# A change to a kernel

A Trainium2 kernel in raw Bass. Each change is traced through the code before it is run; then its result is given, and at the end why.

## The inputs

From the reference program:

~~~python
kernel_name = 'mk_gnn_resnorm_d2_gnn_r64_92fd05'
~~~

The reference program's inputs, by name, type and shape:

~~~text
x: float32 [100000, 64]
src: int32 [50000]
dst: int32 [50000]
edge_weight: float32 [50000]
L0_gnn_W1: float32 [64, 64]
L0_gnn_W2: float32 [64, 64]
L0_gnn_b1: float32 [1, 64]
L0_gnn_b2: float32 [1, 64]
L1_gnn_W1p: float32 [64, 64]
L1_gnn_b1p: float32 [64]
L1_gnn_W2p: float32 [64, 64]
L1_gnn_b2p: float32 [64]
L1_gnn_W1u: float32 [128, 64]
L1_gnn_b1u: float32 [64]
L1_gnn_W2u: float32 [64, 64]
L1_gnn_b2u: float32 [64]
~~~

## The kernel

This version passes the check below. Parts that the changes do not touch are left out, as marked.

~~~python
import numpy as np
import concourse.bass as bass
from concourse import mybir
from contextlib import ExitStack
F32 = mybir.dt.float32
I32 = mybir.dt.int32
ALU = mybir.AluOpType
ACT = mybir.ActivationFunctionType
AX_X = mybir.AxisListType.X
P = 128
D = 64
WT = 4
G = 8
R = WT + G
CR = P * G
GH = G // 2
M8 = D + 1
PAD = 640
ZR = 32
JOIN = 4
L2_EPS = 1e-12
LN_EPS = 1e-5
SLOPE = 0.2
RSQRT_SEED = 0x5F3759DF
def wait(eng, sem, n):
    if n > 0:
        eng.wait_ge(sem, n)
def lies(count, i, ring):
    return len(range(i, count, ring))
def gnn_kernel(nc, x, src, dst, edge_weight, w1a, w2a, b1a, b2a, w1p, b1p, w2p, b2p, w1u, b1u, w2u, b2u, out):
    N = x.shape[0]
    E = src.shape[0]
    EC = E // P
    ER = E - EC * P
    NWIN = -(-E // (WT * P))
    TILES = NWIN * WT
    assert EC < TILES
    NCH = -(-N // CR)
    TAIL = N - (NCH - 1) * CR
    TG = next(g for g in range(G, 0, -1) if TAIL % g == 0 and TAIL // g <= P)
    TP = TAIL // TG
    STEPS = max(NWIN, NCH)
    EARLY = 28 * WT
    BEFORE_SCATTER = 3
    SPAN = ((1, 2, 3, 4), tuple(b % JOIN + 1 for b in range(WT)))
    JW = sum(SPAN[1])
    table = nc.dram_tensor("table", (3 * N + PAD, D), F32, kind="Internal").ap()
    state = nc.dram_tensor("state", (2 * N + PAD, D), F32, kind="Internal").ap()
    joins = nc.dram_tensor("joins", (NWIN, JW, P, P), F32, kind="Internal").ap()
    table_rows = table[0:3 * N, :].rearrange("(n a) f -> n (a f)", a=3)
    state_rows = state[0:2 * N, :].rearrange("(n a) f -> n a f", a=2)
    def chunk(rows, c):
        at = c * CR
        p, g = (TP, TG) if c == NCH - 1 else (P, G)
        return rows[at:at + p * g], p, g
    def clearing():
        at = 0
        while at < N:
            left = min(N - at, P * ZR)
            p = next(p for p in range(P, 0, -1) if left % p == 0 and left // p <= ZR)
            yield at, p, left // p
            at += left
    ctx = ExitStack()
    with ctx:
        def sb(name, shape, dt=F32, c=ctx):
            return c.enter_context(nc.sbuf_tensor(name, shape, dt))
        def pb(name, c, banks=1):
            return c.enter_context(nc.psum_tensor(name, [P, 512] if banks == 1 else [P, banks, 512], F32))
        def sem(name, c=ctx):
            return c.enter_context(nc.semaphore(name))
        node = [sb("node_src", [P, TILES], I32), sb("node_dst", [P, TILES], I32)]
        ew = sb("ew", [P, TILES])
        key = [sb(f"key{n}", [P, TILES]) for n in range(2)]
        sidx = [sb(f"sidx{n}", [P, TILES], I32) for n in range(2)]
        ident = sb("ident", [P, P])
        wz = sb("wz", [P, P])
        bz = sb("bz", [P, 1])
        bz2 = sb("bz2", [P, 1])
        cenz = sb("cenz", [P, M8])
        cen = sb("cen", [P, 2 * M8])
        wp1 = sb("wp1", [P, P])
        bp1 = sb("bp1", [P, 1])
        wp2 = sb("wp2", [P, P])
        bp2 = sb("bp2", [1, WT * D])
        ones = sb("ones", [1, P])
        wu1 = sb("wu1", [P, D])
        bu1 = sb("bu1", [P, 1])
        wu2 = sb("wu2", [P, P])
        bu2 = sb("bu2", [P, 1])
        weight_loads = []
        for t, w in ((wp1, w1p), (wp2, w2p), (wu2, w2u)):
            weight_loads += [(t[0:D, 0:D], w), (t[D:2 * D, D:2 * D], w)]
        weight_loads += [(wz[0:D, 0:D], w2a), (wz[D:2 * D, D:2 * D], w1a), (wu1[:, :], w1u)]
        for t, b in ((bp1, b1p), (bu1, b1u), (bu2, b2u)):
            for h in range(2):
                weight_loads.append((t[h * D:(h + 1) * D, 0:1], b.rearrange("(f o) -> f o", o=1)))
        weight_loads += [(bz[0:D, 0:1], b2a.rearrange("o f -> f o")), (bz[D:2 * D, 0:1], b1a.rearrange("o f -> f o"))]
        for g in range(WT):
            weight_loads.append((bp2[0:1, g * D:(g + 1) * D], b2p.rearrange("(o f) -> o f", o=1)))
        def first_edges():
            c = ExitStack()
            with c:
                XR, TR, MR = 4, 4, 3
                xg = sb("xg", [P, TILES, D], F32, c)
                xin = [sb(f"xin{s}", [P, G, D], F32, c) for s in range(XR)]
                rows2 = [sb(f"rows2_{s}", [P, G, 2, D], F32, c) for s in range(TR)]
                means = [sb(f"means{s}", [P, G], F32, c) for s in range(2)]
                zeros = sb("zeros", [P, ZR, D], F32, c)
                trash_i = sb("trash_i", [P, WT], I32, c)
                trash = [sb(f"trash{n}", [P, WT], F32, c) for n in range(2)]
                shift = [sb(f"shift{n}", [P, TILES], F32, c) for n in range(2)]
                before = [sb(f"before{n}", [P, TILES], F32, c) for n in range(2)]
                earlier = sb("earlier", [P, WT * P], F32, c)
                weigh = [[sb(f"weigh{n}_{s}", [P, sum(SPAN[n]) * P], F32, c) for s in range(2)] for n in range(2)]
                seen = [sb(f"seen{b}", [P, (b + 1) * P], F32, c) for b in range(WT)]
                ms = [sb(f"ms0_{s}", [P, WT, D], F32, c) for s in range(MR)]
                rowp = [[pb(f"rowp{n}_{s}", c) for s in range(2)] for n in range(2)]
                sums = [pb(f"sums0_{s}", c) for s in range(2)]
                prepared, masks, loaded, loaded2, keyed, padded, shifted = (sem(q) for q in (
                    "prepared", "masks", "loaded", "loaded2", "keyed", "padded", "shifted"))
                weights_in, zeroed, zeroed3 = sem("weights_in"), sem("zeroed"), sem("zeroed3")
                x_in = [sem(f"x_in{s}") for s in range(XR)]
                built = [sem(f"built{s}") for s in range(TR)]
                meaned, centred, copied = sem("meaned"), sem("centred"), sem("copied_x")
                joined = [sem(f"joined{s}") for s in range(2)]
                rows_up, weighed, counted = sem("rows_up0"), sem("weighed0"), sem("counted0")
                gated, indexed, indexed1 = sem("gated0"), sem("indexed0"), sem("indexed1")
                COARSE = EARLY // WT // 4 * 4
                RING = 12
                def arrival(k):
                    if k < COARSE:
                        return k // 4, 16 * WT * 4
                    pair = (k - COARSE) // 2
                    of = min(2, NWIN - COARSE - 2 * pair)
                    return COARSE // 4 + pair % RING, 16 * WT * (2 * (pair // RING) + of)
                gathered = [sem(f"gathered0_{q}") for q in range(COARSE // 4 + RING)]
                summed, taken, scattered = sem("summed0"), sem("taken0"), sem("scattered0")
                assert NWIN >= NCH
                order = [(0, 0)]
                done = 0
                for k in range(1, NWIN):
                    order.append((0, k))
                    while done < NWIN and (done <= k - 2 if k < BEFORE_SCATTER + 2 else done * NWIN <= k * (NWIN + 1)):
                        order.append((1, done))
                        done += 1
                order += [(1, w) for w in range(done, NWIN)]
                turn = {nk: q for q, nk in enumerate(order)}
                def block_of(n, k, b):
                    at = sum(SPAN[n][0:b])
                    return weigh[n][k % 2][:, at * P:(at + SPAN[n][b]) * P]
                with nc.Block() as block:
                    @block.sync
                    def _(sp):
                        def load_x(c):
                            of, p, g = chunk(x, c)
                            wait(sp, centred, c - XR + 1)
                            wait(sp, copied, c - XR + 1)
                            sp.dma_start(xin[c % XR][0:p, 0:g, :], of.rearrange("(g p) f -> p g f", g=g)).then_inc(x_in[c % XR], 16)
                        def store_rows(c):
                            to, p, g = chunk(table_rows[:, D:3 * D], c)
                            sp.wait_ge(centred, c + 1)
                            sp.wait_ge(copied, c + 1)
                            sp.dma_start(to.rearrange("(g p) f -> p g f", g=g),
                                         rows2[c % TR][0:p, 0:g, :, :].rearrange("p g a f -> p g (a f)")).then_inc(built[c % TR], 16)
                        def clear(rows, at, p, g, done):
                            sp.dma_start(rows[at:at + p * g, :].rearrange("(p g) f -> p g f", g=g), zeros[0:p, 0:g, :]).then_inc(done, 16)
                        sp.wait_ge(prepared, 1)
                        sp.dma_start(node[0][:, 0:EC], src[0:EC * P].rearrange("(p t) -> p t", p=P)).then_inc(loaded, 16)
                        if ER:
                            sp.dma_start(node[0][0:ER, EC:EC + 1], src[EC * P:E].rearrange("(p t) -> p t", t=1)).then_inc(loaded, 16)
                        for t, s in ((node[1], dst), (ew, edge_weight)):
                            sp.dma_start(t[:, 0:EC], s[0:EC * P].rearrange("(p t) -> p t", p=P)).then_inc(loaded2, 16)
                            if ER:
                                sp.dma_start(t[0:ER, EC:EC + 1], s[EC * P:E].rearrange("(p t) -> p t", t=1)).then_inc(loaded2, 16)
                        sp.wait_ge(prepared, 2)
                        pad = zeros[:, 0:PAD // P, :].rearrange("p r f -> p (r f)")
                        sp.dma_start(table[3 * N:3 * N + PAD, :].rearrange("(p r) f -> p (r f)", p=P), pad).then_inc(zeroed3, 16)
                        for c0 in range(XR):
                            load_x(c0)
                        for piece in clearing():
                            clear(table_rows[:, 0:D], *piece, zeroed3)
                        sp.dma_start(state[2 * N:2 * N + PAD, :].rearrange("(p r) f -> p (r f)", p=P), pad).then_inc(zeroed, 16)
                        sp.wait_ge(prepared, 3)
                        for to, of in weight_loads:
                            sp.dma_start(to, of).then_inc(weights_in, 16)
                        later = list(clearing())
                        for c0 in range(NCH):
                            store_rows(c0)
                            if c0 + XR < NCH:
                                load_x(c0 + XR)
                            if c0 % 3 == 2 and c0 // 3 < len(later):
                                clear(state_rows[:, 1, :], *later[c0 // 3], zeroed)
                        for piece in later[(NCH - 3) // 3 + 1:]:
                            clear(state_rows[:, 1, :], *piece, zeroed)
                        for s in range(TR):
                            sp.wait_ge(built[s], 16 * lies(NCH, s, TR))
                        sp.wait_ge(zeroed, 16 * (1 + len(later)))
                        sp.wait_ge(weights_in, 16 * len(weight_loads))
                    @block.gpsimd
                    def _(pool):
                        def gather(i):
                            pool.indirect_dma_start(out=xg[:, i, :], out_offset=None, in_=x[:, :],
                                                    in_offset=bass.IndirectOffsetOnAxis(ap=node[0][:, i:i + 1], axis=0),
                                                    ).then_inc(gathered[arrival(i // WT)[0]], 16)
                        def upto(k):
                            return min(EARLY + (TILES - EARLY) * k // (NWIN - 4), TILES)
                        def scatter(k):
                            pool.wait_ge(taken, k + 1)
                            pool.wait_ge(indexed, k + 1)
                            wait(pool, scattered, 16 * WT * k)
                            for b in range(WT):
                                i = k * WT + b
                                pool.indirect_dma_start(out=table[:, :], out_offset=bass.IndirectOffsetOnAxis(ap=sidx[0][:, i:i + 1], axis=0),
                                                        in_=ms[k % MR][:, b, :], in_offset=None, compute_op=ALU.add,
                                                        ).then_inc(scattered, 16)
                        pool.memset(ident[:, :], 0.0).then_inc(masks, 1)
                        pool.memset(earlier[:, :], 1.0).then_inc(masks, 1)
                        pool.wait_ge(masks, 2)
                        pool.affine_select(out=ident[:, :], in_=ident[:, :], compare_op=ALU.not_equal, fill=1.0, base=0,
                                           pattern=[[-1, P]], channel_multiplier=1).then_inc(masks, 1)
                        pool.affine_select(out=earlier[:, (WT - 1) * P:WT * P], in_=earlier[:, (WT - 1) * P:WT * P],
                                           compare_op=ALU.is_gt, fill=0.0, base=0, pattern=[[-1, P]], channel_multiplier=1
                                           ).then_inc(masks, 1)
                        pool.iota(trash_i[:, :], pattern=[[P, WT]], base=0, channel_multiplier=1).then_inc(masks, 1)
                        pool.wait_ge(loaded, 16 * (1 + (ER > 0)))
                        for i in range(EARLY):
                            gather(i)
                        pool.wait_ge(zeroed3, 16 * (1 + len(list(clearing()))))
                        for k in range(NWIN):
                            scatter(k)
                            for i in range(upto(k), upto(k + 1)):
                                gather(i)
                        pool.wait_ge(scattered, 16 * TILES)
                    @block.tensor
                    def _(pe):
                        def spread_rows(n, k):
                            q = turn[n, k]
                            if k >= 2:
                                pe.wait_ge(counted, turn[n, k - 2] + 1)
                            for b in range(WT):
                                i = k * WT + b
                                last = pe.transpose(rowp[n][k % 2][:, b * P:(b + 1) * P], key[n][:, i:i + 1].to_broadcast([P, P]),
                                                    ident[:, :])
                            last.then_inc(rows_up, 1)
                        def join(k):
                            pe.wait_ge(weighed, turn[0, k] + 1)
                            q, landed = arrival(k)
                            pe.wait_ge(gathered[q], landed)
                            wait(pe, taken, k - 1)
                            for a in range(WT):
                                for b in range(a, WT):
                                    last = pe.matmul(sums[k % 2][:, a * D:(a + 1) * D], block_of(0, k, b)[:, a * P:(a + 1) * P],
                                                     xg[:, k * WT + b, :], start=b == a, stop=b == WT - 1)
                            last.then_inc(summed, 1)
                        pe.wait_ge(masks, 5)
                        pe.wait_ge(padded, 2)
                        for n, k in order:
                            spread_rows(n, k)
                            if n == 0 and k >= 1:
                                join(k - 1)
                        join(NWIN - 1)
                    @block.scalar
                    def _(act):
                        def copy_x(c0):
                            act.wait_ge(x_in[c0 % XR], 16 * (c0 // XR + 1))
                            wait(act, built[c0 % TR], 16 * (c0 // TR))
                            act.activation(rows2[c0 % TR][:, :, 0, :], xin[c0 % XR][:, :, :], ACT.Copy).then_inc(copied, 1)
                        def take(k):
                            act.wait_ge(summed, k + 1)
                            wait(act, scattered, 16 * WT * (k - MR + 1))
                            act.activation(ms[k % MR][:, :, :].rearrange("p a f -> p (a f)"), sums[k % 2][:, 0:WT * D],
                                           ACT.Copy).then_inc(taken, 1)
                        def store_join(w):
                            act.wait_ge(weighed, turn[1, w] + 1)
                            act.dma_start(joins[w].rearrange("b p f -> p b f"), weigh[1][w % 2][:, :].rearrange("p (b f) -> p b f", f=P)
                                          ).then_inc(joined[w % 2], 16)
                        for n, k in order:
                            if n == 1:
                                store_join(k)
                                continue
                            if k >= 1:
                                take(k - 1)
                            if k < NCH:
                                copy_x(k)
                        take(NWIN - 1)
                        for s in range(2):
                            act.wait_ge(joined[s], 16 * lies(NWIN, s, 2))
                    @block.vector
                    def _(dve):
                        def build(c0):
                            s = c0 % TR
                            dve.wait_ge(x_in[c0 % XR], 16 * (c0 // XR + 1))
                            wait(dve, centred, c0 - 1)
                            dve.tensor_reduce(means[c0 % 2][:, :], xin[c0 % XR][:, :, :], AX_X, ALU.add).then_inc(meaned, 1)
                            wait(dve, built[s], 16 * (c0 // TR))
                            dve.wait_ge(meaned, c0 + 1)
                            dve.scalar_tensor_tensor(
                                out=rows2[s][:, :, 1, :], in0=means[c0 % 2][:, :].rearrange("p (g o) -> p g o", o=1).to_broadcast([P, G, D]),
                                scalar=-1.0 / D, in1=xin[c0 % XR][:, :, :], op0=ALU.mult, op1=ALU.add).then_inc(centred, 1)
                        def equal_rows(n, k):
                            q = turn[n, k]
                            dve.wait_ge(rows_up, q + 1)
                            if n == 0:
                                wait(dve, summed, k - 1)
                            else:
                                wait(dve, joined[k % 2], 16 * (k // 2))
                            for b in range(WT):
                                i, m = k * WT + b, SPAN[n][b]
                                last = dve.tensor_scalar(block_of(n, k, b), rowp[n][k % 2][:, (b + 1 - m) * P:(b + 1) * P],
                                                         key[n][:, i:i + 1], ew[:, i:i + 1], ALU.is_equal, ALU.mult)
                            last.then_inc(weighed, 1)
                            wait(dve, counted, q)
                            for b in range(WT):
                                i, m = k * WT + b, SPAN[n][b]
                                last = dve.scalar_tensor_tensor(
                                    out=seen[b][:, 0:m * P], in0=rowp[n][k % 2][:, (b + 1 - m) * P:(b + 1) * P],
                                    scalar=key[n][:, i:i + 1], in1=earlier[:, (WT - m) * P:WT * P], op0=ALU.is_equal, op1=ALU.mult,
                                    accum_out=before[n][:, i:i + 1])
                            last.then_inc(counted, 1)
                        def scatter_rows(k):
                            at = slice(k * WT, (k + 1) * WT)
                            dve.wait_ge(counted, turn[0, k] + 1)
                            dve.scalar_tensor_tensor(out=shift[0][:, at], in0=before[0][:, at], scalar=0.0, in1=shift[0][:, at],
                                                     op0=ALU.is_equal, op1=ALU.mult).then_inc(gated, 1)
                            dve.wait_ge(gated, k + 1)
                            dve.tensor_tensor(sidx[0][:, at], shift[0][:, at], trash[0][:, :], ALU.add).then_inc(indexed, 1)
                        def per_tile(t):
                            return t[:, :].rearrange("p (k b) -> p k b", b=WT)
                        for t in node:
                            dve.memset(t[:, EC:TILES], 0)
                        dve.memset(ew[:, EC:TILES], 0.0).then_inc(prepared, 1)
                        dve.memset(zeros[:, :, :], 0.0).then_inc(prepared, 1)
                        for t in (wp1, wp2, wu2, wz):
                            dve.memset(t[:, :], 0.0)
                        dve.memset(ones[:, :], 1.0)
                        dve.memset(cen[:, :], 0.0).then_inc(prepared, 1)
                        dve.memset(key[0][:, EC:TILES], 3.0 * N)
                        dve.memset(key[1][:, EC:TILES], 2.0 * N + 1).then_inc(keyed, 1)
                        dve.wait_ge(masks, 5)
                        dve.tensor_scalar(trash[0][:, :], trash_i[:, :], 3.0 * N + 1, None, ALU.add)
                        dve.tensor_scalar(trash[1][:, :], trash_i[:, :], 2.0 * N + 2, None, ALU.add).then_inc(keyed, 1)
                        dve.wait_ge(prepared, 3)
                        for h in range(2):
                            r, c0 = slice(h * D, (h + 1) * D), h * M8
                            dve.tensor_scalar(cen[r, c0:c0 + D], ident[r, h * D:(h + 1) * D], 1.0 / D, None, ALU.subtract)
                            dve.memset(cen[r, c0 + D:c0 + M8], D ** -0.5)
                            dve.tensor_scalar(cenz[r, 0:D], ident[r, h * D:(h + 1) * D], 1.0 / D, None, ALU.subtract)
                            dve.memset(cenz[r, D:M8], D ** -0.5)
                        dve.wait_ge(loaded, 16 * (1 + (ER > 0)))
                        dve.wait_ge(loaded2, 32 * (1 + (ER > 0)))
                        dve.wait_ge(keyed, 2)
                        for n, scale, first in ((0, 3.0, 0.0), (1, 2.0, 1.0)):
                            last = dve.tensor_scalar(key[n][:, 0:EC], node[1 - n][:, 0:EC], scale, first, ALU.mult, ALU.add)
                            if ER:
                                last = dve.tensor_scalar(key[n][0:ER, EC:EC + 1], node[1 - n][0:ER, EC:EC + 1], scale, first, ALU.mult, ALU.add)
                            last.then_inc(padded, 1)
                        dve.wait_ge(padded, 2)
                        for n in range(2):
                            dve.tensor_tensor(per_tile(shift[n]), per_tile(key[n]),
                                              trash[n][:, :].rearrange("p (o b) -> p o b", o=1).to_broadcast([P, NWIN, WT]),
                                              ALU.subtract).then_inc(shifted, 1)
                        dve.wait_ge(shifted, 2)
                        for n, k in order:
                            equal_rows(n, k)
                            if n == 0:
                                scatter_rows(k)
                                if k < NCH:
                                    build(k)
                        dve.wait_ge(weights_in, 16 * len(weight_loads))
                        dve.tensor_scalar(bz2[:, :], bz[:, :], SLOPE, None, ALU.mult)
                        dve.wait_ge(counted, len(order))
                        dve.scalar_tensor_tensor(out=shift[1][:, :], in0=before[1][:, :], scalar=0.0, in1=shift[1][:, :],
                                                 op0=ALU.is_equal, op1=ALU.mult).then_inc(indexed1, 1)
                        dve.wait_ge(indexed1, 1)
                        dve.tensor_tensor(per_tile(sidx[1]), per_tile(shift[1]),
                                          trash[1][:, :].rearrange("p (o b) -> p o b", o=1).to_broadcast([P, NWIN, WT]),
                                          ALU.add).then_inc(indexed1, 1)
        def second_edges():
            c = ExitStack()
            with c:
                SB, SY, SW, SM = 6, 4, 3, 3
                box = [sb(f"box{s}", [P, R, 3, D], F32, c) for s in range(SB)]
                y = [sb(f"y{s}", [P, R, D], F32, c) for s in range(SY)]
                turned_s = [sb(f"turned_s{q}", [P, 4 * P], F32, c) for q in range(3)]
                leaky = [[sb(f"leaky{s}_{q}", [P, 4 * P], F32, c) for q in range(3)] for s in range(2)]
                sq_o = sb("sq_o", [P, R, M8], F32, c)
                sq_y = sb("sq_y", [P, R, D], F32, c)
                v2 = [sb(f"v2_{s}", [P, 2, R], F32, c) for s in range(2)]
                root = [sb(f"root{s}", [P, 2, R], F32, c) for s in range(2)]
                mid = [sb(f"mid{m}", [P, 2, R], F32, c) for m in range(4)]
                weigh = [sb(f"weigh_in{s}", [P, JW * P], F32, c) for s in range(SW)]
                nt_s = sb("nt_s", [P, 2 * P], F32, c)
                g1 = sb("g1", [P, 2 * P], F32, c)
                g2 = [sb(f"g2_{s}", [P, WT * D], F32, c) for s in range(2)]
                ms = [sb(f"ms1_{s}", [P, WT, D], F32, c) for s in range(SM)]
                turned_p = [pb(f"turned_p{s}", c) for s in range(2)]
                z_p = [pb(f"z_p{s}", c) for s in range(2)]
                o_p = pb("o_p", c, 2)
                ffn = pb("ffn", c)
                ffo = pb("ffo", c)
                gathered = [sem(f"gathered1_{s}") for s in range(SB)]
                loaded = [sem(f"loaded1_{s}") for s in range(SB)]
                joined = [sem(f"joined1_{s}") for s in range(SW)]
                stored = [sem(f"stored1_{s}") for s in range(SY)]
                HALVES = WT // JOIN
                scattered = [sem(f"scattered1_{h}") for h in range(HALVES)]
                multiplied, turned, turned_in, z_up, sloped, leaked, o_up = (sem(f"{q}1") for q in (
                    "multiplied", "turned", "turned_in", "z_up", "sloped", "leaked", "o_up"))
                squared, summed_o, squared_y, summed_y, guarded, chain, scaled, added, normed = (sem(f"{q}1") for q in (
                    "squared", "summed_o", "squared_y", "summed_y", "guarded", "chain", "scaled", "added", "normed"))
                nt_up, nt_in, mixed, gelu1, mixed2, gelu2, summed, taken, preset = (sem(f"{q}1") for q in (
                    "nt_up", "nt_in", "mixed", "gelu1", "mixed2", "gelu2", "summed", "taken", "preset"))
                ROUNDS = NWIN + 6
                def wide(t):
                    return t.rearrange("p (g o) -> p g o", o=1).to_broadcast([P, R, D])
                def banks(t, width):
                    return t[:, :, 0:R // 2 * M8].rearrange("p b (g f) -> p b g f", g=R // 2)[:, :, :, 0:width]
                def halves(t):
                    return t.rearrange("p (b g) f -> p b g f", b=2)
                with nc.Block() as block:
                    @block.sync
                    def _(sp):
                        def load(i):
                            s = i % SB
                            wait(sp, added, i - SB + 1)
                            rows, p, g = chunk(table_rows, i)
                            sp.dma_start(box[s][0:p, WT:WT + g, :, :].rearrange("p g a f -> p g (a f)"),
                                         rows.rearrange("(g p) f -> p g f", g=g)).then_inc(loaded[s], 16)
                        def load_join(i):
                            wait(sp, summed, i - SW + 1)
                            sp.dma_start(weigh[i % SW][:, :].rearrange("p (b f) -> p b f", f=P), joins[i].rearrange("b p f -> p b f")).then_inc(joined[i % SW], 16)
                        def store(i):
                            sp.wait_ge(normed, i + 1)
                            rows, p, g = chunk(state_rows[:, 0, :], i)
                            sp.dma_start(rows.rearrange("(g p) f -> p g f", g=g), y[i % SY][0:p, WT:WT + g, :]
                                         ).then_inc(stored[i % SY], 16)
                        for i in range(NWIN + 7):
                            if i < NWIN:
                                load(i)
                            if 0 <= i - 6 < NWIN:
                                load_join(i - 6)
                            if 0 <= i - 7 < NWIN:
                                store(i - 7)
                        for s in range(SY):
                            sp.wait_ge(stored[s], 16 * lies(NWIN, s, SY))
                    @block.gpsimd
                    def _(pool):
                        def gather(i, h):
                            if h == 0:
                                wait(pool, added, i - SB + 1)
                            for b in range(JOIN * h, JOIN * (h + 1)):
                                at = i * WT + b
                                pool.indirect_dma_start(out=box[i % SB][:, b, :, :].rearrange("p a f -> p (a f)"), out_offset=None,
                                                        in_=table_rows[:, :],
                                                        in_offset=bass.IndirectOffsetOnAxis(ap=node[1][:, at:at + 1], axis=0),
                                                        ).then_inc(gathered[i % SB], 16)
                        def scatter(k, h):
                            if h == 0:
                                pool.wait_ge(taken, k + 1)
                                wait(pool, scattered[HALVES - 1], 16 * JOIN * k)
                            else:
                                pool.wait_ge(scattered[h - 1], 16 * JOIN * (k + 1))
                            for b in range(JOIN * h, JOIN * (h + 1)):
                                at = k * WT + b
                                pool.indirect_dma_start(out=state[:, :], out_offset=bass.IndirectOffsetOnAxis(ap=sidx[1][:, at:at + 1], axis=0),
                                                        in_=ms[k % SM][:, b, :], in_offset=None, compute_op=ALU.add,
                                                        ).then_inc(scattered[h], 16)
# ... lines 468 to 488 left out
                        def products(i, q):
                            n = 3 * i + q
                            pe.wait_ge(turned_in, n + 1)
                            wait(pe, leaked, n - 1)
                            pe.matmul(z_p[n % 2][:, :], wz[:, :], turned_s[q][:, :], start=True, stop=True).then_inc(z_up, 1)
# ... lines 494 to 503 left out
                        def turn_neighbours(i):
                            pe.wait_ge(normed, i + 1)
                            wait(pe, nt_in, i)
                            for q in range(2):
                                last = pe.transpose(ffn[:, q * P:(q + 1) * P], y[i % SY][:, 2 * q:2 * q + 2, :].rearrange("p a f -> p (a f)"),
                                                    ident[:, :])
                            last.then_inc(nt_up, 1)
                        def first_product(i):
                            pe.wait_ge(nt_in, i + 1)
                            wait(pe, gelu1, i)
                            pe.matmul(ffn[:, 2 * P:4 * P], wp1[:, :], nt_s[:, :], start=True, stop=True).then_inc(mixed, 1)
                        def second_product(i):
                            pe.wait_ge(gelu1, i + 1)
                            wait(pe, gelu2, i)
                            pe.matmul(ffo[:, 0:WT * D], ones[:, :], bp2[:, :], start=True, stop=False)
                            for q in range(2):
                                last = pe.matmul(ffo[:, q * P:(q + 1) * P], g1[:, q * P:(q + 1) * P], wp2[:, :],
                                                 start=False, stop=q == 1)
                            last.then_inc(mixed2, 1)
                        def join(i):
                            pe.wait_ge(joined[i % SW], 16 * (i // SW + 1))
                            pe.wait_ge(gelu2, i + 1)
                            wait(pe, taken, i)
                            for a in range(WT):
                                until = a // JOIN * JOIN + JOIN
                                for b in range(a, until):
                                    at = sum(SPAN[1][0:b]) + a % JOIN
                                    last = pe.matmul(ffo[:, (WT + a) * D:(WT + a + 1) * D], weigh[i % SW][:, at * P:(at + 1) * P],
                                                     g2[i % 2][:, b * D:(b + 1) * D], start=b == a, stop=b == until - 1)
                            last.then_inc(summed, 1)
                        def of(t, lag, what, *more):
                            if 0 <= t - lag < NWIN:
                                what(t - lag, *more)
# ... lines 537 to 551 left out
                        def evict(i, q):
                            act.wait_ge(turned, 3 * i + q + 1)
                            wait(act, z_up, 3 * (i - 1) + q + 1)
                            act.activation(turned_s[q][:, :], turned_p[(3 * i + q) % 2][:, :], ACT.Copy).then_inc(turned_in, 1)
                        def slope(i, q):
                            act.wait_ge(z_up, 3 * i + q + 1)
                            wait(act, o_up, 2 * (i - 1))
                            act.activation(leaky[i % 2][q][:, :], z_p[(3 * i + q) % 2][:, :], ACT.Identity, bias=bz2[:, 0:1], scale=SLOPE
                                           ).then_inc(sloped, 1)
                        def square(i):
                            act.wait_ge(o_up, 2 * (i + 1))
                            wait(act, summed_o, i)
                            act.activation(halves(sq_o[:, :, :]), banks(o_p, M8), ACT.Square).then_inc(squared, 1)
                        def square_centred(i):
                            act.wait_ge(added, i + 1)
                            wait(act, summed_y, i)
                            act.activation(sq_y[:, :, :], y[i % SY][:, :, :], ACT.Square, scale=D ** -0.5).then_inc(squared_y, 1)
                        def neighbours_in(i):
                            act.wait_ge(nt_up, i + 1)
                            wait(act, mixed, i)
                            act.activation(nt_s[:, :], ffn[:, 0:2 * P], ACT.Copy).then_inc(nt_in, 1)
                        def first_gelu(i):
                            act.wait_ge(mixed, i + 1)
                            wait(act, mixed2, i)
                            act.activation(g1[:, :], ffn[:, 2 * P:4 * P], ACT.Gelu, bias=bp1[:, 0:1]).then_inc(gelu1, 1)
                        def second_gelu(i):
                            act.wait_ge(mixed2, i + 1)
                            wait(act, summed, i - 1)
                            act.activation(g2[i % 2][:, :], ffo[:, 0:WT * D], ACT.Gelu).then_inc(gelu2, 1)
                        def take(i):
                            act.wait_ge(summed, i + 1)
                            for h in range(HALVES):
                                wait(act, scattered[h], 16 * JOIN * (i - SM + 1))
                            act.activation(ms[i % SM][:, :, :].rearrange("p a f -> p (a f)"), ffo[:, WT * D:2 * WT * D],
                                           ACT.Copy).then_inc(taken, 1)
                        def of(t, lag, what, *more):
                            if 0 <= t - lag < NWIN:
                                what(t - lag, *more)
# ... lines 590 to 605 left out
                    def _(dve):
                        links = 0
                        def link(ins):
                            nonlocal links
                            links += 1
                            ins.then_inc(chain, 1)
                            dve.wait_ge(chain, links)
                        def multiply(i):
                            s = i % SB
                            dve.wait_ge(gathered[s], 16 * WT * (i // SB + 1))
                            dve.wait_ge(loaded[s], 16 * (i // SB + 1))
                            dve.tensor_tensor(box[s][:, :, 1, :], box[s][:, :, 1, :], box[s][:, :, 0, :], ALU.mult).then_inc(multiplied, 1)
                        def leak(i, q):
                            n = 3 * i + q
                            dve.wait_ge(sloped, n + 1)
                            dve.scalar_tensor_tensor(out=leaky[i % 2][q][:, :], in0=z_p[n % 2][:, :], scalar=bz[:, 0:1],
                                                     in1=leaky[i % 2][q][:, :], op0=ALU.add, op1=ALU.max).then_inc(leaked, 1)
                        def sum_centred(i):
                            dve.wait_ge(squared_y, i + 1)
                            dve.tensor_reduce(v2[(i + 1) % 2][:, 1, :], sq_y[:, :, :], AX_X, ALU.add).then_inc(summed_y, 1)
                        def sum_outputs(i):
                            dve.wait_ge(squared, i + 1)
                            dve.tensor_reduce(v2[i % 2][:, 0, :], sq_o[:, :, :], AX_X, ALU.add).then_inc(summed_o, 1)
                        def roots(t):
                            at = slice(0 if t - 2 < NWIN else 1, 2 if t >= 3 else 1)
                            v, r = v2[t % 2], root[t % 2]
                            if t >= 3:
                                dve.wait_ge(summed_y, t - 2)
                                dve.tensor_scalar(v[:, 1, :], v[:, 1, :], LN_EPS, None, ALU.add).then_inc(guarded, 1)
                            if t - 2 < NWIN:
                                dve.wait_ge(summed_o, t - 1)
                                dve.tensor_scalar(v[:, 0, :], v[:, 0, :], L2_EPS, None, ALU.max).then_inc(guarded, 1)
                            dve.wait_ge(guarded, min(t - 1, NWIN) + max(t - 2, 0))
                            v, r = v[:, at, :], r[:, at, :]
                            a, b, e, u = (m[:, at, :] for m in mid)
# ... lines 641 to 645 left out
                        def scale(i):
                            s = i % SY
                            wait(dve, stored[s], 16 * (i // SY))
                            wait(dve, nt_up, i - SY + 1)
                            dve.tensor_tensor(halves(y[s][:, :, :]), banks(o_p, D), halves(wide(root[i % 2][:, 0, :])), ALU.mult
                                              ).then_inc(scaled, 1)
                        def add_rows(i):
                            s = i % SY
                            dve.wait_ge(scaled, i + 1)
                            dve.tensor_tensor(y[s][:, :, :], y[s][:, :, :], box[i % SB][:, :, 2, :], ALU.add).then_inc(added, 1)
                        def normalize(i):
                            s = i % SY
                            dve.tensor_tensor(y[s][:, :, :], y[s][:, :, :], wide(root[(i + 1) % 2][:, 1, :]), ALU.mult).then_inc(normed, 1)
                        def of(t, lag, what, *more):
                            if 0 <= t - lag < NWIN:
                                what(t - lag, *more)
# ... lines 662 to 673 left out
        def last_rows():
            c = ExitStack()
            with c:
                SP_, SY, SV = 8, 8, 4
                pair = [sb(f"pair{s}", [P, G, 2, D], F32, c) for s in range(SP_)]
                y = [sb(f"y2_{s}", [P, G, D], F32, c) for s in range(SY)]
                small = {q: [sb(f"{q}2_{s}", [P, G], F32, c) for s in range(SV)] for q in ("ssq", "inv", "var", "rstd")}
# ... lines 681 to 689 left out
                cen_p = [pb(f"cen_p{s}", c, 2) for s in range(2)]
                loaded = [sem(f"loaded2_{s}") for s in range(SP_)]
                stored = [sem(f"stored2_{s}") for s in range(SY)]
                two = lambda name: [sem(f"{name}_{h}") for h in range(2)]
                turned, turned_in, hid_up = two("turned2"), two("turned_in2"), two("hid_up2")
                (half_in, preset, hid_in, out_up, out_in, cen_up, squared, summed_o, guarded_o, inv_in, scaled, added, squared_y,
                 summed_y, guarded_y, rstd_in, normed) = (sem(f"{q}2") for q in (
                     "half_in", "preset", "hid_in", "out_up", "out_in", "cen_up", "squared", "summed_o", "guarded_o", "inv_in", "scaled",
                     "added", "squared_y", "summed_y", "guarded_y", "rstd_in", "normed"))
                def wide(t):
                    return t[:, :].rearrange("p (g o) -> p g o", o=1).to_broadcast([P, G, D])
                def banks(t, width):
                    return t[:, :, 0:GH * M8].rearrange("p b (g f) -> p b g f", g=GH)[:, :, :, 0:width]
                def halves(t):
                    return t.rearrange("p (b g) f -> p b g f", b=2)
                def of(t, lag, what, *more):
                    if 0 <= t - lag < NCH:
                        what(t - lag, *more)
                with nc.Block() as block:
                    @block.sync
                    def _(sp):
                        def load(i):
                            s = i % SP_
                            wait(sp, added, i - SP_ + 1)
                            rows, p, g = chunk(state_rows, i)
                            sp.dma_start(pair[s][0:p, 0:g, :, :].rearrange("p g a f -> p g (a f)"),
                                         rows.rearrange("(p g) a f -> p g (a f)", g=g)).then_inc(loaded[s], 16)
                        def store(i):
                            sp.wait_ge(normed, i + 1)
                            rows, p, g = chunk(out, i)
                            sp.dma_start(rows.rearrange("(p g) f -> p g f", g=g), y[i % SY][0:p, 0:g, :]).then_inc(stored[i % SY], 16)
                        for t in range(NCH + 10):
                            of(t, 0, load)
                            of(t, 10, store)
                        for s in range(SY):
                            sp.wait_ge(stored[s], 16 * lies(NCH, s, SY))
                    @block.gpsimd
                    def _(pool):
                        def inverse_norm(i):
                            pool.wait_ge(guarded_o, i + 1)
                            wait(pool, scaled, i - SV + 1)
                            pool.tensor_tensor(small["inv"][i % SV][:, :], small["ssq"][i % SV][:, :], mhalf[:, :], ALU.pow
                                               ).then_inc(inv_in, 1)
                        def inverse_deviation(i):
                            pool.wait_ge(guarded_y, i + 1)
                            wait(pool, normed, i - SV + 1)
                            pool.tensor_tensor(small["rstd"][i % SV][:, :], small["var"][i % SV][:, :], mhalf[:, :], ALU.pow
                                               ).then_inc(rstd_in, 1)
                        pool.memset(mhalf[:, :], -0.5).then_inc(half_in, 1)
                        pool.wait_ge(half_in, 1)
                        for t in range(NCH + 5):
                            of(t, 5, inverse_deviation)
                            of(t, 2, inverse_norm)
                    @block.tensor
                    def _(pe):
                        def turn(i, h):
                            pe.wait_ge(loaded[i % SP_], 16 * (i // SP_ + 1))
                            wait(pe, turned_in[h], i)
                            for g in range(GH):
                                last = pe.transpose(turned_p[h][:, g * P:(g + 1) * P],
                                                    pair[i % SP_][:, 2 * g + h, :, :].rearrange("p a f -> p (a f)"), ident[:, :])
                            last.then_inc(turned[h], 1)
                        def hidden(i):
                            wait(pe, hid_in, i)
                            for h in range(2):
                                pe.wait_ge(turned_in[h], i + 1)
                                pe.matmul(hid_p[h * D:(h + 1) * D, :], wu1[:, :], turned_s[i % 2][h][:, :], start=True, stop=True
                                          ).then_inc(hid_up[h], 1)
                        def output(i):
                            pe.wait_ge(hid_in, i + 1)
                            wait(pe, out_in, i)
                            pe.matmul(out_p[:, :], wu2[:, :], hid_s[i % 2][:, :], start=True, stop=True).then_inc(out_up, 1)
                        def centre(i):
# ... lines 763 to 769 left out
                            last.then_inc(cen_up, 1)
                        for t in range(NCH + 5):
                            of(t, 5, centre)
                            of(t, 1, turn, 0)
# ... lines 774 to 777 left out
                    def _(act):
                        def gelu_hidden(i):
                            for h in range(2):
                                act.wait_ge(hid_up[h], i + 1)
                            wait(act, out_up, i - 1)
                            act.activation(hid_s[i % 2][:, :], hid_p[:, :], ACT.Gelu, bias=bu1[:, 0:1]).then_inc(hid_in, 1)
                        def gelu_out(i):
                            act.wait_ge(out_up, i + 1)
                            wait(act, cen_up, i - 1)
                            act.activation(out_s[i % 2][:, :], out_p[:, :], ACT.Gelu, bias=bu2[:, 0:1]).then_inc(out_in, 1)
                        def square(i):
                            act.wait_ge(cen_up, i + 1)
                            wait(act, summed_o, i - 1)
                            act.activation(halves(sq_o[i % 2][:, :, :]), banks(cen_p[i % 2], M8), ACT.Square).then_inc(squared, 1)
                        def square_centred(i):
                            act.wait_ge(added, i + 1)
                            wait(act, summed_y, i - 1)
                            act.activation(sq_y[i % 2][:, :, :], y[i % SY][:, :, :], ACT.Square, scale=D ** -0.5).then_inc(squared_y, 1)
                        def evict(i, h):
                            act.wait_ge(turned[h], i + 1)
                            wait(act, hid_up[h], i - 1)
                            act.activation(turned_s[i % 2][h][:, :], turned_p[h][:, :], ACT.Copy).then_inc(turned_in[h], 1)
                        act.activation(hid_s[0][:, 0:1], ident[:, 0:1], ACT.Gelu).then_inc(preset, 1)
                        act.wait_ge(preset, 1)
                        for t in range(NCH + 6):
                            of(t, 3, gelu_out)
                            of(t, 4, square)
# ... lines 805 to 809 left out
                    def _(dve):
                        def sum_outputs(i):
                            dve.wait_ge(squared, i + 1)
                            wait(dve, inv_in, i - SV + 1)
                            dve.tensor_reduce(small["ssq"][i % SV][:, :], sq_o[i % 2][:, :, :], AX_X, ALU.add).then_inc(summed_o, 1)
                        def guard_outputs(i):
                            ssq = small["ssq"][i % SV]
                            dve.wait_ge(summed_o, i + 1)
                            dve.tensor_scalar(ssq[:, :], ssq[:, :], L2_EPS, None, ALU.max).then_inc(guarded_o, 1)
                        def scale(i):
                            s = i % SY
                            dve.wait_ge(inv_in, i + 1)
                            dve.wait_ge(cen_up, i + 1)
                            wait(dve, stored[s], 16 * (i // SY))
                            dve.tensor_tensor(halves(y[s][:, :, :]), banks(cen_p[i % 2], D), halves(wide(small["inv"][i % SV])),
                                              ALU.mult).then_inc(scaled, 1)
                        def add_rows(i):
                            s = i % SY
                            dve.wait_ge(scaled, i + 1)
                            dve.wait_ge(loaded[i % SP_], 16 * (i // SP_ + 1))
                            dve.wait_ge(turned[1], i + 1)
                            dve.tensor_tensor(y[s][:, :, :], y[s][:, :, :], pair[i % SP_][:, :, 0, :], ALU.add).then_inc(added, 1)
                        def sum_centred(i):
                            dve.wait_ge(squared_y, i + 1)
                            wait(dve, rstd_in, i - SV + 1)
                            dve.tensor_reduce(small["var"][i % SV][:, :], sq_y[i % 2][:, :, :], AX_X, ALU.add).then_inc(summed_y, 1)
                        def guard_variance(i):
                            var = small["var"][i % SV]
                            dve.wait_ge(summed_y, i + 1)
                            dve.tensor_scalar(var[:, :], var[:, :], LN_EPS, None, ALU.add).then_inc(guarded_y, 1)
                        def normalize(i):
                            s = i % SY
                            dve.wait_ge(rstd_in, i + 1)
                            dve.wait_ge(squared_y, i + 1)
                            dve.tensor_tensor(y[s][:, :, :], y[s][:, :, :], wide(small["rstd"][i % SV]), ALU.mult).then_inc(normed, 1)
                        for t in range(NCH + 8):
                            of(t, 6, sum_centred)
                            of(t, 5, add_rows)
# ... lines 848 to 855 left out
_INS = ['x', 'src', 'dst', 'edge_weight', 'L0_gnn_W1', 'L0_gnn_W2', 'L0_gnn_b1', 'L0_gnn_b2', 'L1_gnn_W1p', 'L1_gnn_b1p',
        'L1_gnn_W2p', 'L1_gnn_b2p', 'L1_gnn_W1u', 'L1_gnn_b1u', 'L1_gnn_W2u', 'L1_gnn_b2u']
def kernel(**inputs):
    import numpy as _np
    import concourse.bacc as _bacc
    from concourse import mybir as _mybir
    from concourse.bass_utils import run_bass_kernel_spmd as _run
    nc = _bacc.Bacc("TRN2", target_bir_lowering=False, num_devices=1)
    arrays, args = {}, []
    for name in _INS:
        a = _np.ascontiguousarray(inputs[name])
        arrays[f"in_{name}"] = a
        args.append(nc.dram_tensor(f"in_{name}", a.shape, _mybir.dt.from_np(a.dtype), kind="ExternalInput").ap())
    args.append(nc.dram_tensor("out_0", arrays["in_x"].shape, _mybir.dt.float32, kind="ExternalOutput").ap())
    gnn_kernel(nc, *args)
    r = _run(nc, [arrays], core_ids=[0])
    return r.results[0]["out_0"]
~~~

## The check

Each version is built for the chip and then run in the instruction-level simulator with its race detector on. The run must end, and the outputs must be finite and agree with the reference within bounds. A version can fail by a data race, a semaphore race, a deadlock, NaN or inf, wrong values, a read of memory that it has not written, or a refusal by the build. The simulator fills memory that was never written with NaN and refuses most reads of bytes that still belong to an earlier tile.

## Change 1, to the kernel above

~~~diff
--- before.py
+++ after.py
@@ -41,6 +41,8 @@
     TP = TAIL // TG
     STEPS = max(NWIN, NCH)
     EARLY = 28 * WT
+    PICK = 4
+    PICKED = TILES - PICK * WT
     BEFORE_SCATTER = 3
     SPAN = ((1, 2, 3, 4), tuple(b % JOIN + 1 for b in range(WT)))
     JW = sum(SPAN[1])
@@ -131,9 +133,10 @@
                     if k < COARSE:
                         return k // 4, 16 * WT * 4
                     pair = (k - COARSE) // 2
-                    of = min(2, NWIN - COARSE - 2 * pair)
+                    of = min(2, NWIN - PICK - COARSE - 2 * pair)
                     return COARSE // 4 + pair % RING, 16 * WT * (2 * (pair // RING) + of)
                 gathered = [sem(f"gathered0_{q}") for q in range(COARSE // 4 + RING)]
+                picked = [sem(f"picked{w}") for w in range(PICK)]
                 summed, taken, scattered = sem("summed0"), sem("taken0"), sem("scattered0")
                 assert NWIN >= NCH
                 order = [(0, 0)]
@@ -162,6 +165,11 @@
                             sp.wait_ge(copied, c + 1)
                             sp.dma_start(to.rearrange("(g p) f -> p g f", g=g),
                                          rows2[c % TR][0:p, 0:g, :, :].rearrange("p g a f -> p g (a f)")).then_inc(built[c % TR], 16)
+                        def pick(p):
+                            _, rows = nc.values_load_multi_w_load_instructions(
+                                node[0][p:p + 1, PICKED:TILES], engines=(mybir.EngineType.SP,), min_val=0, max_val=N - 1)
+                            for b in range(PICK * WT):
+                                sp.dma_start(xg[p:p + 1, PICKED + b, :], x[bass.ds(rows[b], 1), :]).then_inc(picked[b // WT], 16)
                         def clear(rows, at, p, g, done):
                             sp.dma_start(rows[at:at + p * g, :].rearrange("(p g) f -> p g f", g=g), zeros[0:p, 0:g, :]).then_inc(done, 16)
                         sp.wait_ge(prepared, 1)
@@ -188,6 +196,8 @@
                             store_rows(c0)
                             if c0 + XR < NCH:
                                 load_x(c0 + XR)
+                            for p in range(P * c0 // (NCH - 8), min(P * (c0 + 1) // (NCH - 8), P)):
+                                pick(p)
                             if c0 % 3 == 2 and c0 // 3 < len(later):
                                 clear(state_rows[:, 1, :], *later[c0 // 3], zeroed)
                         for piece in later[(NCH - 3) // 3 + 1:]:
@@ -203,7 +213,7 @@
                                                     in_offset=bass.IndirectOffsetOnAxis(ap=node[0][:, i:i + 1], axis=0),
                                                     ).then_inc(gathered[arrival(i // WT)[0]], 16)
                         def upto(k):
-                            return min(EARLY + (TILES - EARLY) * k // (NWIN - 4), TILES)
+                            return min(EARLY + (PICKED - EARLY) * k // (NWIN - 4), PICKED)
                         def scatter(k):
                             pool.wait_ge(taken, k + 1)
                             pool.wait_ge(indexed, k + 1)
@@ -244,8 +254,11 @@
                             last.then_inc(rows_up, 1)
                         def join(k):
                             pe.wait_ge(weighed, turn[0, k] + 1)
-                            q, landed = arrival(k)
-                            pe.wait_ge(gathered[q], landed)
+                            if k >= NWIN - PICK:
+                                pe.wait_ge(picked[k - NWIN + PICK], 16 * WT * P)
+                            else:
+                                q, landed = arrival(k)
+                                pe.wait_ge(gathered[q], landed)
                             wait(pe, taken, k - 1)
                             for a in range(WT):
                                 for b in range(a, WT):
~~~

### Trace

**Step 1. The hunks.**
- Constants: `PICK = 4`, `PICKED = TILES - PICK * WT`, so the last four windows (16 tiles) are set apart.
- `arrival`: the size of the last pair becomes `min(2, NWIN - PICK - COARSE - 2 * pair)`. Four semaphores `picked0..3` are added.
- SP `pick(p)`: 16 values of `node[0][p, PICKED:TILES]` go into registers, then 16 row DMAs go from `x` into `xg[p, PICKED + b, :]`, each adding 16 to `picked[b // WT]`.
- SP loop: the picks are spread over chunks `c0`, with divisor `NCH - 8`.
- Pool `upto(k)`: `TILES` becomes `PICKED`, and the divisor stays `NWIN - 4`.
- PE `join(k)`: for `k >= NWIN - 4` it waits on `picked`, otherwise on `gathered` as before.

**Step 2. Is `node[0]` complete when SP reads it?** The columns from `EC` are zeroed by DVE before `prepared` reaches 1, and SP waits for that. The source DMA increments `loaded`, on which SP itself never waits. The first `pick` stands after `store_rows(0)`, which has `sp.wait_ge(centred, c + 1)`. `centred` is raised in `build(0)`, which DVE issues after `dve.wait_ge(loaded, 16 * (1 + (ER > 0)))`. The full increment means the data has landed, and the order reaches SP through `centred`. This closes. The remainder row in column `EC` is covered by the same count.

**Step 3. Do the picks cover every row and byte?** The bounds `P * c0 // (NCH - 8)` start at 0 and join without gaps. At `c0 = NCH - 9` the upper bound is `P`. For `c0 = NCH - 8` and later, the lower bound is at least 128 and the upper one is capped at 128, so the range is empty. Each partition is picked once. Windows `NWIN-4..NWIN-1` map to `picked[0..3]`. Each gets 4 DMAs for each of 128 partitions, so 512 × 16 = 8192, and the wait is `16 * WT * P` = 8192. Many DMAs share a semaphore, but only the full total is waited on, so the Trainium skill's DMA warning about partial counts (DMA: Bandwidth & Descriptors) does not bite.

**Step 4. Are the new accesses legal?** Source and destination are both fp32 rows of 64 elements, and SP may issue such a DMA. The index is an I32 tile and padding holds 0, inside `0..N-1`. `xg` has `TILES` columns, so `PICKED + b` stays inside. The Trainium skill does not say how register loads of 16 values are built; the printed lines show no violation.

**Step 5. Can two writers meet in `xg`?** Pool gathers `i < EARLY`, then up to at most `PICKED`. With `PICKED >= EARLY`, the picks write disjoint columns. That inequality means NWIN >= 32. The value of NWIN is not worked out here. `arrival` has 28 coarse windows and a ring of 12 pairs with a wrap count `pair // RING`, which has a purpose only when NWIN is well over 32. A value of 84 serves as the trial below, and the algebra is kept general.

**Step 6. Does the pair count agree?** Let M = NWIN - 4 = 84 - 4 = 80. Gathered windows are 0..79. Pairs start at 28: (28,29), ..., (78,79). For the last pair, number 25, `of = min(2, 80 - 28 - 50)` = 2. An odd M gives 1. The semaphore totals match the gathers issued in each ring slot, provided the gathers are issued.

**Step 7. Are they issued in time?** Pool runs:
`scatter(k)`
`for i in range(upto(k), upto(k + 1)): gather(i)`
`scatter(k)` begins with `pool.wait_ge(taken, k + 1)`. `take(k)` waits for `summed` k + 1, which `join(k)` raises. Hence while `join(k)` waits, Pool can have issued only tiles below `upto(k)`.

The old formula with M = 80 and TILES = 336: `upto(k) = 112 + 224*k // 80`. At k = 0 it is 112 against a need of 16 (coarse group). At k = 40 it is 224 against a need of 168. At k = 78 it is 330 against 320. At k = 79 it is 333 against 320. Up to k = M its lead over 4k is 112 - 96k/M, which never goes below 16 by more than rounding. So the old divisor fitted an endpoint of TILES = 4M + 16.

**Step 8. The new formula.** PICKED = 320, so `upto(k) = 112 + 208*k // 80`.
- k = 0: 112, need 16.
- k = 1: 114, need 16.
- k = 40: 216, need 168 (pair 40, 41).
- k = 72: 112 + 187 = 299, need 296. Passes.
- k = 74: 112 + 192 = 304, need 304 (pair 74, 75). Passes exactly.
- k = 76: 112 + 197 = 309, need 312 (pair 76, 77). Short by 3 tiles.

Is anything else able to issue tiles 309..311? Only Pool's `gather`, and picks begin at 320. `join(76)` waits for the full pair's total on `gathered[q]`. Pool sits in `scatter(76)` on `taken` 77, which needs `take(76)`, then `summed` 77, then `join(76)`. The cycle closes.

**Step 9. Does it depend on the trial NWIN?** For window M-1, the need is 4M tiles. `upto(M-1) = 112 + floor((4M-112)(M-1)/M)` = 4M - ceil(4 - 112/M). For every M > 28 the ceiling is at least 1, so `upto(M-1) < 4M` and `join(M-1)` cannot be met, if an earlier pair has not stopped already. Only NWIN <= 32 escapes, where nothing beyond `EARLY` would have been left to gather and the ring would be idle. The test `k >= NWIN - PICK` does not help, since M-1 is still on the `gathered` branch.

**Step 10. Remaining places.** SP's picks end at `c0 = NCH - 9`, and its `centred` and `copied` waits are met from windows no later than that, below NWIN by the assert. So the picks themselves do not form a cycle. `join(NWIN-4)` would find its picks, but PE does not reach it. The final `pool.wait_ge(scattered, 16 * TILES)` is never reached either.

**Step 11. Weighing.** No race or unwritten read was found in the picks. The gather schedule now reaches `PICKED` only after `scatter(M-1)`, while the join of that window, or of a pair just before it, must precede that scatter. The stall does not depend on timing. What stays open is NWIN, not worked out here, and the builder's treatment of the register loads. The forecast is that PE, ACT and Pool wait on each other near the end of the first edge pass.

Verdict before the run: it deadlocks (chance of passing: 8 in 100).

### Result

The version deadlocked.

~~~text
DeadlockException: Deadlock detected!
simulate(): machine quiescent with 5 timeline(s) still parked — deadlock:
  Core 0: ACT waits for PE, PE waits for PL, PL waits for ACT.
  Core 0: ACT is stuck at I-35087 (EventSemaphore, just before kernel.py:284): summed0 (Sem152) is 88 and must be >= 89. PE I-34179 (Matmult, kernel.py:265) would add 1, but comes 10 instructions after I-34169, where PE is stuck; 9 more instructions would add to it.
  Core 0: PE is stuck at I-34169 (EventSemaphore, just before kernel.py:265): gathered0_13 (Sem142) is 368 and must be >= 384. PL I-31945 (DMACopy, kernel.py:212) would add 16, but comes 10 instructions after I-31930, where PL is stuck.
  Core 0: PL is stuck at I-31930 (EventSemaphore, just before kernel.py:223): taken0 (Sem153) is 88 and must be >= 89. ACT I-35088 (Activation, kernel.py:284) would add 1, but comes 1 instruction after I-35087, where ACT is stuck; 9 more instructions would add to it.
  Core 0: SP is stuck at I-29024 (DMACopy, kernel.py:166): copied_x (Sem120) is 89 and must be >= 90. ACT I-35091 (Activation, kernel.py:280) would add 1, but comes 3 instructions after I-35087, where ACT is stuck; 8 more instructions would add to it.
  Core 0: DVE is stuck at I-38059 (EventSemaphore, just before kernel.py:322): rows_up0 (Sem123) is 179 and must be >= 180. PE I-34184 (Matmult, kernel.py:252) would add 1, but comes 14 instructions after I-34169, where PE is stuck; 16 more instructions would add to it.
~~~

## Trying a fix

Step 9 found this fault. The message's counts give NWIN 98: PE stands in `join(88)`, where `gathered0_13` has 368 of 384, one tile short since `upto(88)` is 359 against 360; `taken0` 89 holds Pool. The repair must bring the divisor forward by `PICK`.

~~~diff
--- before.py
+++ after.py
@@ -214,5 +214,5 @@
                                                     ).then_inc(gathered[arrival(i // WT)[0]], 16)
                         def upto(k):
-                            return min(EARLY + (PICKED - EARLY) * k // (NWIN - 4), PICKED)
+                            return min(EARLY + (PICKED - EARLY) * k // (NWIN - PICK - 4), PICKED)
                         def scatter(k):
                             pool.wait_ge(taken, k + 1)
~~~

`upto(k)` becomes 112 + 264*k // 90: 370 at 88 against 360, 376 at 90 against 368, and 376 at 92 against 376. The slope stays below the passing kernel's 280/94, so no gather that reuses a `gathered` semaphore moves ahead of the joins that wait on its earlier pair. The picks' waits form no cycle. The remaining risk is a fault in the last four windows, which the stall kept from running. Chance of passing: 86 in 100.

The patched version passed the check.

The run confirms the new divisor, and with it the picks and the last four windows, which the stall had kept from finishing; the patched version was not run on a chip. It cures the fault, adds no wait and keeps the whole change. "must bring the divisor forward by `PICK`" is too strong: a divisor of 92, that is `NWIN - 6`, would also meet the totals, exactly at k = 92. The printed code shows no second place to mend.

## Why change 1 failed

The rule comes from the code: a wait is never met when an increment it needs is issued behind another wait that depends on it. Before the change `upto` ended at TILES, and its 16 further tiles kept `upto(88)` at 112 + 280 * 88 // 94 = 374. A chip would hang too (not run); the hang page of the Trainium skill names unsatisfiable waits as a cause.

The trace in hindsight. The forecast before the run was right. Step 8 decided it, by running `upto(k)` against the pair totals, and step 9 made it independent of the trial size; both hold. The trial of 84 windows was a declared guess. The real 98 moves the first shortfall from window 76, three tiles short, to window 88, one tile short, which is before window M-1 = 93, as step 9 allowed. Step 4 left the builder's treatment of the register loads open; the build went through, and the patched version passes with the same picks.

To carry over. When a change takes work out of a paced issue schedule, recompute at each late step what has been issued before the blocking wait against what the consumer's full semaphore total needs, including totals that cover a pair of windows. A lowered end point with an unchanged divisor can use up the lead.
